# A change to a kernel

A Trainium2 kernel in raw Bass. Each change is traced through the code before it is run; then its result is given, and at the end why.

## The inputs

From the reference program:

~~~python
kernel_name = 'mk_early_fusion_embed_d1_tok_img768_r4_dbb2b8'
~~~

The reference program's inputs, by name, type and shape:

~~~text
x: float32 [32, 3, 84, 84]
x_txt: int32 [32, 128]
L0_tok_conv_w: float32 [192, 3, 16, 16]
L0_tok_conv_b: float32 [192]
L0_tok_wq: float32 [192, 192]
L0_tok_bq: float32 [192]
L0_tok_wk: float32 [192, 192]
L0_tok_bk: float32 [192]
L0_tok_wv: float32 [192, 192]
L0_tok_bv: float32 [192]
L0_tok_wo: float32 [192, 192]
L0_tok_bo: float32 [192]
L0_txt_quantum_params: float32 [8000, 3, 6, 2]
L0_txt_post_w: float32 [192, 6]
L0_txt_post_b: float32 [192]
L0_attn_w_qkv: float32 [192, 2304]
L0_attn_b_qkv: float32 [2304]
L0_attn_w_out: float32 [768, 192]
L0_attn_b_out: float32 [192]
L0_ffn_gate_w: float32 [192, 16]
L0_ffn_gate_b: float32 [16]
L0_ffn_bias: float32 [16]
L0_ffn_Wu: float32 [16, 192, 128]
L0_ffn_bu: float32 [16, 128]
L0_ffn_Wg: float32 [16, 192, 128]
L0_ffn_bg: float32 [16, 128]
L0_ffn_Wd: float32 [16, 128, 192]
L0_ffn_bd: float32 [16, 192]
L0_ffn_sWu: float32 [192, 128]
L0_ffn_sbu: float32 [128]
L0_ffn_sWg: float32 [192, 128]
L0_ffn_sbg: float32 [128]
L0_ffn_sWd: float32 [128, 192]
L0_ffn_sbd: float32 [192]
~~~

## The kernel

This version passes the check below. Parts that the changes do not touch are left out, as marked.

~~~python
from contextlib import ExitStack
import numpy as np
import concourse.bass as bass
from concourse import mybir
F32 = mybir.dt.float32
F32R = mybir.dt.float32r
BF16 = mybir.dt.bfloat16
I32 = mybir.dt.int32
U32 = mybir.dt.uint32
ALU = mybir.AluOpType
ACT = mybir.ActivationFunctionType
AX = mybir.AxisListType
ENG = mybir.EngineType
P = 128
NB = 32
BB = 4
TURNS = NB // BB
TXT = 128
IMG = 25
SLOT = 32
SEQ = TXT + IMG
SPAN = TXT + SLOT
TILES = BB + 1
D = 192
DB = D - P
PIX = 768
KP = PIX // P
HEADS, HD = 12, 16
HT = HEADS // 4
VD = HD + 1
QK = 768
KQ = QK // P
E, HID = 16, 128
ES = E + 1
G = 8
NQ = 6
FFPAD = TILES * P
STATES = 6
TWO_PI = 6.283185
CHUNKS = ((0, 8), (8, 16), (16, 32))
EARLY = 8
ROUND = 12582912.0
BIG = 3.0e38
SENTINEL, PICKED = -3.2e38, 3.2e38
EPS = 1e-5
RSQRT_MAGIC = float(0x5f3759df)
C1, S1, CP1, SP1, C2, S2, CP2, SP2, C3, S3 = [NQ * i for i in range(10)]
NTRIG = NQ * 10
GROUPS = 1
GT = TURNS // GROUPS
TPG = GT * TILES
TOPK = 4
GTOK = GT * BB * SEQ
CAP = GTOK + P
DUMMY = E * CAP
TRASH = DUMMY + P
XROWS = TRASH + GT * P * TOPK
BLOCKS = (GTOK * TOPK - E) // P + E
PAIRS = BLOCKS // 2
MAXDUM = 16
assert BLOCKS == 2 * PAIRS and BLOCKS - GTOK * TOPK // P <= MAXDUM
WCOL = P + 2 * DB
ROW = WCOL + 2 * E
NTOK = TURNS * TILES * P
YTRASH = NTOK * TOPK
YROWS = YTRASH + GROUPS * 2 * E * P
SLOTS_X, SLOTS_Y, SLOTS_T = 6, 4, 4
WA_H, WA_L, WB, WD_H, WD_L, WCOLS = 0, 256, 512, 768, 960, 1152
STAGE_COLS = 960
STAGES = 2
K_IOTA, K_VALID, K_TOK, K_PAD, K_BLK, K_MASK, K_END = np.cumsum([0, E, TILES, TILES, GT * TOPK, 2, BB]).tolist()
def order():
    image = {0: 0.88, 1: 3.74, 2: 5.13, 3: 5.45, 4: 6.12, 5: 7.5, "5b": 7.61, "5c": 7.73, "evT": 8.06, 6: 8.23, "embB": 8.86,
             7: 10.25, "embA": 10.44, 8: 10.79, 9: 11.17}
    attend = {0: 13.94, 1: 14.3, 2: 15.19, 3: 16.52, 4: 17.9, 5: 18.35, "5b": 20.58, 6: 21.52, 7: 21.72, 8: 24.24}
    route = {0: 24.44, 1: 25.44, 2: 26.28, "2b": 26.84, 3: 27.33, 4: 28.55, 5: 34.04, 6: 34.83, 7: 37.15}
    steps = [(10 * t + at, stage, i, t) for t in range(TURNS)
             for stage, ats in (("image", image), ("attend", attend), ("route", route)) for i, at in ats.items()]
    return [s[1:] for s in sorted(steps)]
ORDER = order()
SEQUENCE = [("shared", g, i) if kind == 0 else ("expert", g, i)
            for g in range(GROUPS) for kind, n in ((0, TPG // 2), (1, PAIRS)) for i in range(n)]
NPAIR = len(SEQUENCE)
LOADS = [sum(1 if SEQUENCE[p][0] == "shared" else 2 for p in range(q % SLOTS_X, q + 1, SLOTS_X)) for q in range(NPAIR)]
TILE_LOADS = [sum(1 if m % TILES < BB else BB for m in range(k % SLOTS_T, k + 1, SLOTS_T)) for k in range(TURNS * TILES)]
EXPERTS = [sum(s[0] == "expert" for s in SEQUENCE[:q]) for q in range(NPAIR + 1)]
FIRST_SUM = TPG // 2 + PAIRS + 6
EARLY_SUMS = (GROUPS - 1) * TPG
INIT_ROWS = 14 if GROUPS == 1 else 6
def lane(turn):
    return turn // GT * 2 + turn % 2
def nth(turn):
    return turn % GT // 2 + 1
class Chain:
    def __init__(self, eng, sem):
        self.eng, self.sem, self.n = eng, sem, 0
    def mark(self, ins):
        self.n += 1
        ins.then_inc(self.sem, 1)
    def wait(self):
        self.eng.wait_ge(self.sem, self.n)
    def link(self, ins):
        self.mark(ins)
        self.wait()
def early_fusion(nc, patches, tokens, conv_w, conv_b, wq, wk, wv, wo, tok_const, params, post_w,
# ... lines 106 to 108 left out
    with ctx:
        def sb(name, shape, dt=F32):
            return ctx.enter_context(nc.sbuf_tensor(name, shape, dt))
        def sem(name):
            return ctx.enter_context(nc.semaphore(name))
        bank = [ctx.enter_context(nc.psum_tensor(f"bank{i}", [P, 512], F32)) for i in range(8)]
        c0, c1, c2, a0, a1, a2, r0, r1 = bank
        xs = [nc.dram_tensor(f"xs{g}", (XROWS, ROW), F32, kind="Internal").ap() for g in range(GROUPS)]
        xd = nc.dram_tensor("xd", (NTOK, WCOL), F32, kind="Internal").ap()
        bugd = nc.dram_tensor("bugd", (2, ES, 2 * HID), F32, kind="Internal").ap()
        ytok = nc.dram_tensor("ytok", (YROWS, D), F32, kind="Internal").ap()
        p0 = ExitStack()
        def sb0(name, shape):
            return p0.enter_context(nc.sbuf_tensor(name, shape, F32))
        trig = sb0("trig", [P, NTRIG, NB])
        tables_of = []
        for i, (t0, t1) in enumerate(CHUNKS):
            n = t1 - t0
            shapes = dict(Mt=(6, NQ), AT=(3, NQ), AM=(6, NQ), PZ=(4,), TL=(4,), E01=(4,), E11=(4,), W4=(8, 4), PS=(2, 2, 2), PD=(2, 2, 2),
                          T1=(2, 2, 2), T2=(2, 2, 2), T3=(2, 2, 2), RR=(2, 2, 2), HH=(2, 2, 2), QX=(2,), QY=(2,), QZ=(2,), AA=(3, 3),
                          SM=(8,), ZV=(NQ,), XV=(NQ,), LS=(NQ, STATES, 4), KT=(NQ, 2, 4), TS=(STATES, 2, 4))
# ... lines 130 to 135 left out
        wkeep = sb("wkeep", [P, TURNS * TILES, ES])
        table = [sb(f"table{g}", [P, 4], I32) for g in range(GROUPS)]
        starts = [sb(f"starts{g}", [P, E], I32) for g in range(GROUPS)]
        h2 = sb("h2", [P, TURNS * TILES, D])
        kc = sb("kc", [P, K_END])
        spare = sb("spare", [P, 1])
        p1 = ExitStack()
        def sb1(name, shape, dt=F32):
            return p1.enter_context(nc.sbuf_tensor(name, shape, dt))
# ... lines 145 to 147 left out
        KB = DB + 1 + 2 * BB
# ... lines 149 to 153 left out
        MA, MB = sb1("MA", [P, D + 1]), sb1("MB", [DB + 1, D + 1])
        OA, OB = sb1("OA", [P, D]), sb1("OB", [DB + 1, D])
# ... lines 156 to 207 left out
        tokb = sb1("tokb", [P, TILES])
        slot_i = [sb1(f"slot_i{i}", [P, TILES, TOPK], I32) for i in range(2)]
        cnt = sb1("cnt", [P, E])
        nblk_i = sb1("nblk_i", [P, E], I32)
        nblk = sb1("nblk", [P, E])
# ... lines 213 to 217 left out
        XT, UG, Y, AT_ = bank[0:2], bank[2:4], bank[4:6], bank[6:8]
# ... lines 219 to 225 left out
        yidx = sb("yidx", [P, SLOTS_Y, 2], I32)
        yt = sb("yt", [P, SLOTS_T, TOPK, D])
        ot = sb("ot", [P, SLOTS_T, D])
        h2f = h2[:, :, :].rearrange("p t d -> p (t d)")
        stage = [h2f[:, (TURNS - 2) * TILES * D + i * STAGE_COLS:(TURNS - 2) * TILES * D + (i + 1) * STAGE_COLS] for i in range(STAGES)]
        BIGW = KQ * (D + 1)
# ... lines 232 to 237 left out
        names = """tokens_in patches_in conv_in proj_in ident_in loads_big txt_in gate_in consts_in init_out0 init_out1 bias_in
# ... lines 239 to 245 left out
            x2_done x2_act x2_dve gate_done lsub_ready lexp_ready keep_ready order_ready ksum_ready pos_done slot_ready rank_ready
            scattered0 scattered1 scattered2 scattered3 cnt_done table_ready
            xr_in0 xr_in1 xr_in2 xr_in3 xr_in4 xr_in5 xt_done high_ready low_ready lowB_ready ug_done sl_ready act_ready at_done ah_ready al_ready dn_done y0_ready y1_ready
            yidx_ready y_out0 y_out1 y_out2 y_out3 yt_clear yt_in0 yt_in1 yt_in2 yt_in3 sum_ready
            out_stored0 out_stored1 out_stored2 out_stored3""".split()
        S = {n: sem(n) for n in names}
        def at(eng, name, count):
            if count > 0:
                eng.wait_ge(S[name], count)
        block = ctx.enter_context(nc.Block())
        def chunks(width):
            step = STAGE_COLS // width
            return [(e, min(ES, e + step)) for e in range(0, ES, step)]
        UG_CHUNKS, WD_CHUNKS = chunks(HID), chunks(D)
        staged = [(kind, e0, e1) for kind in ("uA", "gA", "uB", "gB") for e0, e1 in UG_CHUNKS] \
            + [("d", e0, e1) for e0, e1 in WD_CHUNKS]
        WEIGHT_STEPS = {("image", k, t): 4 * (t - 3) + j for t in range(3, 7) for j, k in enumerate((1, 3, 6, 8))}
        def weights_of(kind, e0, e1):
            if kind == "d":
                return wx[:, e0:e1, WD_H:WD_H + D], wx[:, e0:e1, WD_L:WD_L + D]
            c = HID if kind[0] == "g" else 0
            if kind[1] == "A":
                return wx[:, e0:e1, WA_H + c:WA_H + c + HID], wx[:, e0:e1, WA_L + c:WA_L + c + HID]
            both = wx[:, e0:e1, WB + c:WB + c + HID]
            return both, wx[DB:P, e0:e1, WB + c:WB + c + HID]
        def run(eng, image, attend, route, weights=None):
            for stage_, step, turn in ORDER:
                (image if stage_ == "image" else attend if stage_ == "attend" else route)(step, turn)
                if weights and (stage_, step, turn) in WEIGHT_STEPS:
                    weights(WEIGHT_STEPS[stage_, step, turn])
        def tile_of(turn, t):
            return turn * TILES + t
        def circuit_consts(eng, own, chunk):
            T = tables_of[chunk]
            Mt, LS, TL, HH = (T[n] for n in ("Mt", "LS", "TL", "HH"))
            own.mark(eng.memset(Mt[:, 2, :, :], 1.0))
            own.mark(eng.memset(LS[:, 0, :, :, :], 0.0))
            own.mark(eng.memset(TL[:, 3, :], 1.0))
            own.mark(eng.memset(HH[:, :, :, :, :], 0.0))
# ... lines 285 to 298 left out
        def circuit(eng, own, chunk):
            T = tables_of[chunk]
            Mt, AT, AM, PZ, TL, E01, E11, W4, PS, PD, T1, T2, T3, RR, HH, QX, QY, QZ, AA, SM, ZV, XV, LS, KT, TS = T.values()
            def tt(out_, a, b, op):
                own.mark(eng.tensor_tensor(out_, a, b, op))
            def cp(out_, a):
                own.mark(eng.tensor_copy(out_, a))
# ... lines 306 to 310 left out
            X, Y, Z, X_, NY = (Mt[:, r, :, :] for r in (0, 1, 3, 4, 5))
            AX, AY, AZ = (AT[:, r, :, :] for r in range(3))
# ... lines 313 to 371 left out
            def transfer(j):
                tt(TS[:, :, :, :, :].rearrange("p v b s t -> p v b (s t)"),
                   KT[:, j, :, :, :].rearrange("p b s t -> p b (s t)").unsqueeze(1).to_broadcast([P, STATES, 2, 4 * n]),
                   LS[:, j - 1, :, :, :].rearrange("p v s t -> p v (s t)").unsqueeze(2).to_broadcast([P, STATES, 2, 4 * n]), mul)
            def gather_states(j):
                for q in range(2):
                    o = LS[:, j, :, 1:3, :] if q == 0 else LS[:, j, :, 0:4:3, :]
                    tt(o, TS[:, :, :, q, :], TS[:, :, :, 2 + q, :], add)
# ... lines 380 to 473 left out
        def _(sp):
            def load(dst, src, name):
                sp.dma_start(dst, src).then_inc(S[name], 16)
            def load_stage(i):
                kind, e0, e1 = staged[i]
                at(sp, "stage_free", i - STAGES + 1)
                src, width = {"uA": (wuA_in, HID), "gA": (wgA_in, HID), "uB": (wuB_in, HID), "gB": (wgB_in, HID),
                              "d": (wd, D)}[kind]
                load(stage[i % STAGES][:, 0:(e1 - e0) * width], src[:, e0 * width:e1 * width], f"stage{i % STAGES}_in")
# ... lines 483 to 508 left out
            load(bias_raw, bias2[:, 0:2 * HID], "bias_in")
            load(bdn[:, :], bias2[:, 2 * HID:], "bias_in")
            for g in range(GROUPS):
                load(xs[g][DUMMY:TRASH, :], init_in[g, 1], f"init_out{g}")
            def image_(s, turn):
                if s == 1 and turn + 1 < TURNS:
                    sp.wait_ge(S["conv_done"], turn + 1)
                    load(patch_sb[:, :, :], patches[turn + 1], "patches_in")
            def attend(s, turn):
                if s == 8:
                    sp.wait_ge(S["dup_ready"], turn + 1)
                    sp.dma_start(xd[turn * TILES * P:(turn + 1) * TILES * P, :].rearrange("(t p) c -> p t c", p=P),
                                 rowbuf[turn % 2][:, :, 0:WCOL]).then_inc(S[f"xd_out{turn}"], 16)
            def init_rows(g):
                sp.wait_ge(S["table_ready"], 2 * (g + 1))
                for e0 in range(0, E, 4):
                    _, rows = nc.values_load_multi_w_load_instructions(starts[g][0:1, e0:e0 + 4], engines=[ENG.SP],
                                                                       min_val=0, max_val=DUMMY - P)
                    for r in rows:
                        sp.dma_start(xs[g][bass.ds(r, P), :], init_in[g, 0]).then_inc(S[f"init_out{g}"], 16)
            def route(s, turn):
                if s == 7 and turn == GT - 1 and GROUPS > 1:
                    init_rows(0)
            def weights(i):
                if i == 0:
                    sp.wait_ge(S["bug_ready"], 1)
                    for k in range(2):
                        sp.dma_start(bugd[k], bug[k * SLOT:k * SLOT + ES, :].bitcast(F32)).then_inc(S["bug_out"], 16)
                if i + STAGES < len(staged):
                    load_stage(i + STAGES)
            def image(s, turn):
                image_(s, turn)
                if s == 7 and turn == 2:
                    sp.wait_ge(S["ev_ready"], TURNS)
                    for i in range(STAGES):
                        load_stage(i)
            run(sp, image, attend, route, weights)
            def load_pair(q):
                kind, g, i = SEQUENCE[q]
                m = q - SLOTS_X
                if q == 0:
                    sp.wait_ge(S["aout_done"], TILES * TURNS)
                    sp.wait_ge(S["x2n_act"], 3 * TURNS)
                    sp.wait_ge(S["x2n_dve"], 2 * TURNS)
                    sp.wait_ge(S["bug_out"], 32)
                    load(wb2[DB:DB + 2, :, :].bitcast(F32), bugd, "wb_in")
                if m >= 0:
                    sp.wait_ge(S["y0_ready"], m + 1)
                    sp.wait_ge(S["y1_ready"], m + 1)
                    at(sp, "yidx_ready", 2 * EXPERTS[m + 1])
                dst = xr[:, q % SLOTS_X, :, :]
                if kind == "shared":
                    for turn in sorted({(g * TPG + 2 * i + j) // TILES for j in range(2)}):
                        sp.wait_ge(S[f"xd_out{turn}"], 16)
                    t0 = (g * TPG + 2 * i) * P
                    sp.dma_start(dst[:, :, 0:WCOL], xd[t0:t0 + 2 * P, :].rearrange("(j p) c -> p j c", p=P)).then_inc(S[f"xr_in{q % SLOTS_X}"], 16)
                    return
                if i == 0:
                    sp.wait_ge(S["table_ready"], 2 * (g + 1))
                    sp.wait_ge(S[f"scattered{2 * g}"], 16 * TPG * TOPK // 2)
                    sp.wait_ge(S[f"scattered{2 * g + 1}"], 16 * TPG * TOPK // 2)
                    sp.wait_ge(S[f"init_out{g}"], 16 * (1 + E))
                _, regs = nc.values_load_multi_w_load_instructions(table[g][i:i + 1, 0:4], engines=[ENG.SP],
                                                                   min_val=0, max_val=DUMMY)
                for j in range(2):
                    sp.dma_start(dst[:, j, :], xs[g][bass.ds(regs[2 + j], P), :]).then_inc(S[f"xr_in{q % SLOTS_X}"], 16)
            loads_t = [0]
            def load_tile(k):
                g, t = k // TPG, k % TILES
                for slot in range(SLOTS_Y):
                    sp.wait_ge(S[f"y_out{slot}"], 32 * len(range(slot, PAIRS * (g + 1), SLOTS_Y)))
                sp.wait_ge(S["yt_clear"], 1)
                at(sp, "sum_ready", k - SLOTS_T + 1)
                dst = yt[:, k % SLOTS_T, :, :].rearrange("p r d -> p (r d)")
                src = ytok[k * P * TOPK:(k + 1) * P * TOPK, :].rearrange("(p r) d -> p (r d)", r=TOPK)
                if t < BB:
                    sp.dma_start(dst, src).then_inc(S[f"yt_in{k % SLOTS_T}"], 16)
                else:
                    for j in range(BB):
                        rows = slice(j * SLOT, j * SLOT + IMG)
                        sp.dma_start(dst[rows], src[rows]).then_inc(S[f"yt_in{k % SLOTS_T}"], 16)
            for q in range(NPAIR):
                if q == INIT_ROWS:
                    init_rows(GROUPS - 1)
                load_pair(q)
                k = q - FIRST_SUM
                if 0 <= k < EARLY_SUMS:
                    load_tile(k)
            for k in range(EARLY_SUMS, TURNS * TILES):
                load_tile(k)
            for slot in range(SLOTS_T):
                sp.wait_ge(S[f"out_stored{slot}"], 16 * TILE_LOADS[TURNS * TILES - SLOTS_T + slot])
        @block.gpsimd
        def _(pool):
            def gather(par, t0, t1, name):
                for t in range(t0, t1):
                    pool.indirect_dma_start(out=par[:, t - t0, :], out_offset=None, in_=params,
                                            in_offset=bass.IndirectOffsetOnAxis(ap=idx_sb[:, t:t + 1].bitcast(U32), axis=0))\
                        .then_inc(S[name], 16)
            own = Chain(pool, S["pool_own"])
            def tt(out_, a, b, op):
                own.mark(pool.tensor_tensor(out_, a, b, op))
# ... lines 611 to 628 left out
            def image(s, turn):
                return
            def attend(s, turn):
                return
            def route(s, turn):
                if s == 5:
                    pool.wait_ge(S["keep_ready"], turn + 1)
                    src = kpad[2 * (turn % 2)]
                    for n, shift in enumerate((1, 2, 4)):
                        dst = kpad[1 + 2 * (n % 2)]
                        tt(dst[:, :, 8:], src[:, :, 8:], src[:, :, 8 - shift:8 + E - shift], ALU.add)
                        own.wait()
                        src = dst
                    pool.tensor_tensor(kpad[3][:, :, 8:], src[:, :, 8:], src[:, :, 0:E], ALU.add).then_inc(S["rank_ready"], 1)
                    own.mark(pool.tensor_scalar(tokb[:, :], kc[:, K_TOK:K_PAD], float(turn * TILES * P * TOPK), None, ALU.add))
                    own.wait()
                    pool.wait_ge(S["rank_ready"], turn + 1)
                    if turn >= 2:
                        pool.wait_ge(S[f"scattered{lane(turn - 2)}"], 16 * TILES * TOPK * nth(turn - 2))
                    pool.tensor_tensor(rowbuf[turn % 2][:, :, WCOL + 1:ROW:2], kpad[3][:, :, 8:],
                                       tokb[:, :].unsqueeze(2).to_broadcast([P, TILES, E]), ALU.add).then_inc(S["order_ready"], 1)
                if s == 7:
                    pool.wait_ge(S["slot_ready"], turn + 1)
                    pool.wait_ge(S["order_ready"], turn + 1)
                    pool.wait_ge(S["dup_ready"], turn + 1)
                    for t in range(TILES):
                        for r in range(TOPK):
                            pool.indirect_dma_start(
                                out=xs[turn // GT], in_=rowbuf[turn % 2][:, t, :], in_offset=None,
                                out_offset=bass.IndirectOffsetOnAxis(ap=slot_i[turn % 2][:, t, r:r + 1].bitcast(U32), axis=0))\
                                .then_inc(S[f"scattered{lane(turn)}"], 16)
            run(pool, image, attend, route)
            pool.wait_ge(S["aout_done"], TILES * TURNS)
# ... lines 662 to 664 left out
            def scatter(q):
                kind, g, i = SEQUENCE[q]
                if kind == "shared":
                    return
                n = EXPERTS[q]
                pool.wait_ge(S["yidx_ready"], 2 * (n + 1))
                for j, name in enumerate(("y0_ready", "y1_ready")):
                    pool.wait_ge(S[name], q + 1)
                    pool.indirect_dma_start(
                        out=ytok, in_=ysb[:, n % SLOTS_Y, j, :], in_offset=None,
                        out_offset=bass.IndirectOffsetOnAxis(ap=yidx[:, n % SLOTS_Y, j:j + 1].bitcast(U32), axis=0))\
                        .then_inc(S[f"y_out{n % SLOTS_Y}"], 16)
# ... lines 677 to 679 left out
        def _(act):
            def copy(dst, src, name):
                nc.scalar.copy(dst, src).then_inc(S[name], 1)
            def sines(dst, src, raw, done):
                act.wait_ge(S[raw], 1)
                nc.scalar.activation(dst, src.rearrange("p (a t) -> p a t", t=dst.shape[2]), ACT.Sin, scale=TWO_PI)\
                  .then_inc(S[done], 1)
# ... lines 687 to 690 left out
            def normalize(dst, src, stat, tiles, done):
                for t in tiles:
                    nc.scalar.activation(dst[t], src[t], ACT.Identity, bias=stat["nmr"][:, t:t + 1], scale=stat["rstd"][:, t:t + 1])\
                      .then_inc(S[done], 1)
# ... lines 695 to 729 left out
            def attend(s, turn):
# ... lines 731 to 764 left out
                if s == 8:
                    act.wait_ge(S["nmr2_ready"], turn + 1)
                    if turn >= 2:
                        act.wait_ge(S[f"scattered{lane(turn - 2)}"], 16 * TILES * TOPK * nth(turn - 2))
                        act.wait_ge(S[f"xd_out{turn - 2}"], 16)
                    normalize([rowbuf[turn % 2][:, t, 0:D] for t in range(TILES)],
# ... lines 771 to 775 left out
            def route(s, turn):
                if s == 0:
                    act.wait_ge(S["x2_done"], 2 * turn + 1)
                    copy(x2A[:, 0:BB * TXT], r0[:, :], "x2_act")
                    copy(x2B[0:DB + 1, 0:BB * TXT], r1[0:DB + 1, :], "x2_act")
                if s == "2b":
                    act.wait_ge(S["lsub_ready"], turn + 1)
                    nc.scalar.activation(lg[:, :, :], lg[:, :, :], ACT.Exp).then_inc(S["lexp_ready"], 1)
            def weights(i):
                kind, e0, e1 = staged[i]
                if i == 0:
                    act.wait_ge(S["bias_in"], 32)
                    copy(bug[:, :], bias_raw, "stage_high")
                act.wait_ge(S[f"stage{i % STAGES}_in"], 16 * (i // STAGES + 1))
                width = D if kind == "d" else HID
                copy(weights_of(kind, e0, e1)[0], stage[i % STAGES][:, 0:(e1 - e0) * width].rearrange("p (e d) -> p e d", d=width),
                     "stage_high")
            run(act, image, attend, route, weights)
            def split_high(q):
                if q >= NPAIR:
                    return
                act.wait_ge(S["xt_done"], q + 1)
                at(act, "ug_done", q - 1)
                copy(hl_h[:, q % 2, :], XT[q % 2][:, :], "high_ready")
            def gate_act(q):
                act.wait_ge(S["ug_done"], q + 1)
                at(act, "act_ready", q - 1)
                nc.scalar.activation(glu[:, q % 2, :, :], UG[q % 2][:, :].rearrange("p (j n) -> p j n", j=2)[:, :, 0:HID], ACT.Silu)\
                  .then_inc(S["sl_ready"], 1)
            def act_high(q):
                act.wait_ge(S["at_done"], q + 1)
                at(act, "dn_done", 2 * (q - 1))
                if SEQUENCE[q][0] == "shared":
                    copy(wt[:, q % 2, :], AT_[q % 2][0:ES, 2 * P:4 * P], "wt_ready")
                copy(a_h[:, q % 2, :], AT_[q % 2][:, 0:2 * P], "ah_ready")
            def weigh(q):
                kind, g, i = SEQUENCE[q]
                if kind == "shared":
                    return
                n = EXPERTS[q]
                _, regs = nc.values_load_multi_w_load_instructions(
                    table[g][i:i + 1, 0:4], engines=[ENG.Activation], min_val=0, max_val=E - 1,
                    skip_runtime_bounds_check_because="the table's first two numbers are kept within the experts when it is made")
                act.wait_ge(S["dn_done"], 2 * q + 1)
                at(act, f"y_out{n % SLOTS_Y}", 32 * (n // SLOTS_Y))
                w = xr[:, q % SLOTS_X, 0, WCOL:ROW].rearrange("p (e k) -> p e k", k=2)[:, bass.ds(regs[0], 1), 0]
                nc.scalar.activation(ysb[:, n % SLOTS_Y, 0, :], Y[0][:, 0:D], ACT.Copy, scale=w).then_inc(S["y0_ready"], 1)
            def store_tile(k):
                turn, t = k // TILES, k % TILES
                act.wait_ge(S["sum_ready"], k + 1)
                if t < BB:
                    act.dma_start(out[turn * BB + t, IMG:SEQ, :], ot[:, k % SLOTS_T, :]).then_inc(S[f"out_stored{k % SLOTS_T}"], 16)
                else:
                    for j in range(BB):
                        act.dma_start(out[turn * BB + j, 0:IMG, :], ot[j * SLOT:j * SLOT + IMG, k % SLOTS_T, :])\
                            .then_inc(S[f"out_stored{k % SLOTS_T}"], 16)
            def low_weights(e):
                copy(wb2[0:DB, e, :], wx[0:DB, e, WB:WB + 2 * HID], "wb_ready")
            split_high(0)
            low_weights(E)
            for q in range(NPAIR + 1):
                if q < E:
                    low_weights(q)
                if q:
                    act_high(q - 1)
                split_high(q + 1)
                if q < NPAIR:
                    gate_act(q)
                if q:
                    weigh(q - 1)
                k = q - FIRST_SUM - 1
                if 0 <= k < EARLY_SUMS:
                    store_tile(k)
            for k in range(EARLY_SUMS, TURNS * TILES):
                store_tile(k)
        @block.vector
        def _(dve):
            v = nc.vector
            own = Chain(dve, S["dve_own"])
            def copy(dst, src, name):
                v.tensor_copy(dst, src).then_inc(S[name], 1)
            def carry_wait():
                own.mark(v.memset(spare[:, :], 0.0))
            def ln_stats(src, stat, t):
                own.mark(v.bn_stats(stat["stats"][:, t, :], src))
# ... lines 861 to 878 left out
            def normalize(dst, src, stat, tiles, done):
                for t in tiles:
                    v.tensor_scalar(dst[t], src[t], stat["mv"][:, t, 0:1], stat["rstd"][:, t:t + 1],
                                    ALU.subtract, ALU.mult).then_inc(S[done], 1)
# ... lines 883 to 901 left out
            def products(first):
                if first:
                    dve.wait_ge(S["mm_big"], 2)
                    v.tensor_copy(MA[:, :], a0[:, 0:D + 1]).then_inc(S["products_ready"], 1)
                    v.tensor_copy(MB[:, :], a1[0:DB + 1, 0:D + 1]).then_inc(S["products_ready"], 1)
                    return
                dve.wait_ge(S["mm_big"], 4)
                v.tensor_copy(OA[:, :], r0[:, 0:D]).then_inc(S["products_ready"], 1)
                own.link(v.tensor_copy(OB[:, :], r1[0:DB + 1, 0:D]))
                v.tensor_tensor(OB[DB:DB + 1, :], OB[DB:DB + 1, :], bo_sb[DB:DB + 1, :], ALU.add).then_inc(S["products_ready"], 1)
            def image(s, turn):
                if s == 3 and turn == 0:
                    for _ in first_circuit:
                        pass
# ... lines 916 to 972 left out
            def attend(s, turn):
# ... lines 974 to 1019 left out
                if s == 8:
                    dve.wait_ge(S["nmr2_ready"], turn + 1)
                    if turn >= 2:
                        dve.wait_ge(S[f"scattered{lane(turn - 2)}"], 16 * TILES * TOPK * nth(turn - 2))
                        dve.wait_ge(S[f"xd_out{turn - 2}"], 16)
                    normalize([rowbuf[turn % 2][:, t, 0:D] for t in range(TILES)],
                              [h2[:, tile_of(turn, t), :] for t in range(TILES)], ln[1], (3, 4), "x2n_dve")
            def route(s, turn):
                if s == 1:
                    dve.wait_ge(S["x2_done"], 2 * turn + 2)
                    copy(x2A[:, BB * TXT:FFPAD], r0[:, 0:P], "x2_dve")
                    copy(x2B[0:DB + 1, BB * TXT:FFPAD], r1[0:DB + 1, 0:P], "x2_dve")
                if s == "2b":
                    dve.wait_ge(S["gate_done"], turn + 1)
                    lp = r0[:, 0:TILES * E].rearrange("p (t e) -> p t e", t=TILES)
                    own.link(v.tensor_reduce(lmax[:, :], lp, AX.X, ALU.max))
                    v.tensor_tensor(lg[:, :, :], lp, lmax[:, :].unsqueeze(2).to_broadcast([P, TILES, E]), ALU.subtract)\
                     .then_inc(S["lsub_ready"], 1)
                if s == 3:
                    dve.wait_ge(S["lexp_ready"], turn + 1)
                    own.link(v.tensor_reduce(lsum[:, :], lg[:, :, :], AX.X, ALU.add))
                    own.link(v.reciprocal(lsum[:, :], lsum[:, :]))
                    own.link(v.tensor_tensor(score[:, :, :], lg[:, :, :], lsum[:, :].unsqueeze(2).to_broadcast([P, TILES, E]), ALU.mult))
                    own.link(v.tensor_tensor(sbias[:, :, 0:E], score[:, :, :],
                                             bias_sb[:, :].unsqueeze(1).to_broadcast([P, TILES, E]), ALU.add))
                    own.mark(v.tensor_tensor(gsum[:, :, 0:G], groups[:, :, :, 0], groups[:, :, :, 1], ALU.add))
                    own.wait()
                    top4(gsum, G)
                    kept = keep[:, :, 0:G].unsqueeze(3).to_broadcast([P, TILES, G, 2])
                    own.mark(v.tensor_tensor(groups, groups, kept, ALU.mult))
                    own.link(v.tensor_scalar(drop[:, :, :], keep[:, :, 0:G], BIG, -BIG, ALU.mult, ALU.add))
                    own.mark(v.tensor_tensor(groups, groups, drop[:, :, :].unsqueeze(3).to_broadcast([P, TILES, G, 2]), ALU.add))
                if s == 4:
                    own.wait()
                    top4(sbias, E)
                    at(dve, "order_ready", turn - 1)
                    valid = kc[:, K_VALID:K_TOK].unsqueeze(2).to_broadcast([P, TILES, E])
                    own.mark(v.tensor_tensor(kpad[2 * (turn % 2)][:, :, 8:], keep[:, :, :], valid, ALU.mult))
                    own.link(v.tensor_tensor(keep_b[:, :, :], keep[:, :, :], valid, ALU.mult))
                    own.mark(v.scalar_tensor_tensor(out=wkeep[:, turn * TILES:(turn + 1) * TILES, 0:E], in0=score[:, :, :], scalar=2.5,
                                                    in1=keep[:, :, :], op0=ALU.mult, op1=ALU.mult))
                    v.scalar_tensor_tensor(out=rowbuf[turn % 2][:, :, WCOL:ROW:2], in0=score[:, :, :], scalar=2.5, in1=keep[:, :, :],
                                           op0=ALU.mult, op1=ALU.mult).then_inc(S["keep_ready"], 1)
                if s == 5:
                    now, nxt = ksum[turn % 2], ksum[(turn + 1) % 2]
                    own.link(v.tensor_reduce(kturn[:, :], kpad[2 * (turn % 2)][:, :, 8:].rearrange("p t e -> p e t"), AX.X, ALU.add))
                    if turn % GT:
                        v.tensor_tensor(nxt[:, :], now[:, :], kturn[:, :], ALU.add).then_inc(S["ksum_ready"], 1)
                    else:
                        v.tensor_copy(nxt[:, :], kturn[:, :]).then_inc(S["ksum_ready"], 1)
                if s == 6:
                    dve.wait_ge(S["pos_done"], turn + 1)
                    if turn >= 2:
                        dve.wait_ge(S[f"scattered{lane(turn - 2)}"], 16 * TILES * TOPK * nth(turn - 2))
                    own.link(v.tensor_tensor(slotv[:, :, :], r1[:, 0:TILES * E].rearrange("p (t e) -> p t e", t=TILES),
                                             kc[:, K_IOTA:K_VALID].unsqueeze(1).to_broadcast([P, TILES, E]), ALU.add))
                    own.link(v.tensor_tensor(slotv[:, :, :], slotv[:, :, :], kpad[2 * (turn % 2)][:, :, 8:], ALU.mult))
                    carry_wait()
                    for t in range(TILES):
                        own.mark(v.max(top8[:, t, :], slotv[:, t, :]))
                    own.wait()
                    pads = kc[:, K_PAD + (turn % GT) * TOPK:K_PAD + (turn % GT + 1) * TOPK]
                    own.link(v.tensor_tensor(top8[:, BB, 0:TOPK], top8[:, BB, 0:TOPK], pads, ALU.add))
                    v.tensor_scalar(slot_i[turn % 2][:, :, :], top8[:, :, 0:TOPK], -1.0, None, ALU.add).then_inc(S["slot_ready"], 1)
                if s == 7 and turn % GT == GT - 1:
                    tables(turn // GT)
            def tables(g):
                dve.wait_ge(S["cnt_done"], g + 1)
                own.link(v.tensor_copy(cnt[:, :], r0[:, 0:E]))
                own.mark(v.scalar_tensor_tensor(out=starts[g][:, :], in0=kc[:, K_IOTA:K_VALID], scalar=-1.0, in1=cnt[:, :],
                                                op0=ALU.add, op1=ALU.add))
                own.link(v.tensor_scalar(nblk_i[:, :], cnt[:, :], float(P - 1), None, ALU.add))
                own.link(v.tensor_scalar(nblk_i[:, :], nblk_i[:, :], 7, None, ALU.logical_shift_right))
                own.mark(v.tensor_copy(nblk[:, :], nblk_i[:, :]))
                own.link(v.tensor_copy(scan[0][:, 8:], nblk_i[:, :]))
                for n, shift in enumerate((1, 2, 4, 8)):
                    src, dst = scan[n % 2], scan[1 - n % 2]
                    own.link(v.tensor_tensor(dst[:, 8:], src[:, 8:], src[:, 8 - shift:8 + E - shift], ALU.add))
                ends = scan[0][:, 8:]
                two = lambda ap: ap.unsqueeze(1).to_broadcast([P, 2, E])
                block_no = kc[:, K_BLK:K_MASK]
                own.link(v.tensor_tensor(cmpb, block_no.unsqueeze(2).to_broadcast([P, 2, E]), two(ends), ALU.is_ge))
                own.mark(v.tensor_tensor(cmpn, cmpb, two(nblk[:, :]), ALU.mult))
                own.link(v.tensor_reduce(t2[0], cmpb, AX.X, ALU.add))
                own.link(v.tensor_reduce(t2[1], cmpn, AX.X, ALU.add))
                own.mark(v.tensor_tensor(t2[2], block_no, t2[1], ALU.subtract))
                own.mark(v.tensor_scalar(t2[3], cmpb[:, :, E - 1], -1.0, 1.0, ALU.mult, ALU.add))
                own.wait()
                own.mark(v.scalar_tensor_tensor(out=t2[4], in0=t2[2], scalar=-float(E), in1=cmpb[:, :, E - 1],
                                                op0=ALU.add, op1=ALU.mult))
                own.mark(v.scalar_tensor_tensor(out=t2[5], in0=t2[2], scalar=float(P), in1=t2[3],
                                                op0=ALU.mult, op1=ALU.mult))
                own.wait()
                v.tensor_tensor(table[g][:, 0:2], t2[0], t2[4], ALU.add).then_inc(S["table_ready"], 1)
                v.scalar_tensor_tensor(out=table[g][:, 2:4], in0=t2[0], scalar=float(CAP), in1=t2[5],
                                       op0=ALU.mult, op1=ALU.add).then_inc(S["table_ready"], 1)
            def weights(i):
                kind, e0, e1 = staged[i]
                if i == 0:
                    dve.wait_ge(S["stage_high"], 1)
                    dve.wait_ge(S["bias_in"], 32)
                    low = slice(SLOT, 2 * SLOT)
                    v.tensor_tensor(bug[low, :], bias_raw[low, :], bug[low, :].bitcast(F32), ALU.subtract).then_inc(S["bug_ready"], 1)
                dve.wait_ge(S["stage_high"], i + 2)
                width = D if kind == "d" else HID
                raw = stage[i % STAGES][:, 0:(e1 - e0) * width].rearrange("p (e d) -> p e d", d=width)
                high, low = weights_of(kind, e0, e1)
                if kind[1:] == "B":
                    v.tensor_tensor(low, raw[DB:P], low.bitcast(F32), ALU.subtract).then_inc(S["stage_free"], 1)
                else:
                    v.tensor_tensor(low, raw, high.bitcast(F32), ALU.subtract).then_inc(S["stage_free"], 1)
            run(dve, image, attend, route, weights)
            def split_low(q):
                if q >= NPAIR:
                    return
                dve.wait_ge(S["high_ready"], q + 1)
                at(dve, "ug_done", q - 1)
                if q == 0:
                    own.link(v.memset(hl_l[DB:DB + 2, :, 2 * P:4 * P].bitcast(F32), 1.0))
                for part, done in ((np.s_[:, 0:2 * P], "low_ready"), (np.s_[0:DB, 2 * P:4 * P], "lowB_ready")):
                    rows, cols = part
                    v.tensor_tensor(hl_l[rows, q % 2, cols], XT[q % 2][rows, cols], hl_h[rows, q % 2, cols].bitcast(F32), ALU.subtract)\
                     .then_inc(S[done], 1)
            def gated(q):
                dve.wait_ge(S["sl_ready"], q + 1)
                at(dve, "at_done", q - 1)
                v.tensor_tensor(act_t[:, q % 2, :, :], UG[q % 2][:, :].rearrange("p (j n) -> p j n", j=2)[:, :, HID:2 * HID],
                                glu[:, q % 2, :, :], ALU.mult).then_inc(S["act_ready"], 1)
            def act_low(q):
                dve.wait_ge(S["ah_ready"], q + 1)
                at(dve, "dn_done", 2 * (q - 1))
                v.tensor_tensor(a_l[:, q % 2, :], AT_[q % 2][:, 0:2 * P], a_h[:, q % 2, :].bitcast(F32), ALU.subtract).then_inc(S["al_ready"], 1)
            def weigh(q):
                kind, g, i = SEQUENCE[q]
                if kind == "shared":
                    for j, name in enumerate(("y0_ready", "y1_ready")):
                        dve.wait_ge(S["dn_done"], 2 * q + j + 1)
                        sum_ = h2[:, g * TPG + 2 * i + j, :]
                        v.tensor_tensor(sum_, Y[j][:, 0:D], sum_, ALU.add).then_inc(S[name], 1)
                    return
# ... lines 1160 to 1170 left out
            def add_up(k):
                dve.wait_ge(S[f"yt_in{k % SLOTS_T}"], 16 * TILE_LOADS[k])
                if k >= SLOTS_T:
                    dve.wait_ge(S[f"out_stored{k % SLOTS_T}"], 16 * TILE_LOADS[k - SLOTS_T])
                rows, o = yt[:, k % SLOTS_T, :, :], ot[:, k % SLOTS_T, :]
                own.link(v.tensor_tensor(rows[:, 0:2, :], rows[:, 0:2, :], rows[:, 2:4, :], ALU.add))
                own.link(v.tensor_tensor(o, rows[:, 0, :], rows[:, 1, :], ALU.add))
                v.tensor_tensor(o, o, h2[:, k, :], ALU.add).then_inc(S["sum_ready"], 1)
# ... lines 1179 to 1193 left out
        def _(pe):
            mm = nc.tensor.matmul
            def tr(dst, src):
                return nc.tensor.transpose(dst, src, ident[:, :])
            def big_products(first):
                x, y = (a0, a1) if first else (r0, r1)
                w1 = D + 1 if first else D
                pe.wait_ge(S["loads_big"], 48 if first else 80)
                l = wbig[0].rearrange("p (k n) -> p k n", k=KQ)
                r = wbig[1][:, 0:KQ * w1].rearrange("p (k n) -> p k n", k=KQ)
                for b, lo, hi in ((x, 0, P), (y, P, D + 1)):
                    for k in range(KQ):
                        ins = mm(b[0:hi - lo, 0:w1], l[:, k, lo:hi], r[:, k, :], start=(k == 0), stop=(k == KQ - 1))
                    ins.then_inc(S["mm_big"], 1)
# ... lines 1208 to 1340 left out
            def route(s, turn):
                x = rowbuf[turn % 2]
                if s == 0:
                    pe.wait_ge(S["x2n_act"], 3 * turn + 3)
                    pe.wait_ge(S["x2n_dve"], 2 * turn + 2)
                    at(pe, "lsub_ready", turn)
                    at(pe, "slot_ready", turn)
                    for t in range(BB):
                        tr(r0[:, t * P:(t + 1) * P], x[:, t, 0:P])
                        ins = tr(r1[0:DB + 1, t * P:(t + 1) * P], x[:, t, P - 1:D])
                    ins.then_inc(S["x2_done"], 1)
                if s == 1:
                    pe.wait_ge(S["x2_act"], 2 * turn + 2)
                    tr(r0[:, 0:P], x[:, BB, 0:P])
                    tr(r1[0:DB + 1, 0:P], x[:, BB, P - 1:D]).then_inc(S["x2_done"], 1)
                if s in (2, "2b"):
                    if s == 2:
                        pe.wait_ge(S["x2_dve"], 2 * turn + 2)
                        mm(r0[:, 0:TILES * E], ones[:, :], gbias[:, :].unsqueeze(1).to_broadcast([P, TILES, E]), start=True, stop=False)
                    for t in range(3) if s == 2 else range(3, TILES):
                        c = slice(t * P, (t + 1) * P)
                        mm(r0[:, t * E:(t + 1) * E], x2A[:, c], gwA[:, :], start=False, stop=False)
                        ins = mm(r0[:, t * E:(t + 1) * E], x2B[0:DB + 1, c], gwB[:, :], start=False, stop=(t == TILES - 1))
                    if s == "2b":
                        ins.then_inc(S["gate_done"], 1)
                if s == 5:
                    pe.wait_ge(S["keep_ready"], turn + 1)
                    first = turn % GT == 0
                    mm(r1[:, 0:TILES * E], tri_b[:, :], keep_b[:, :, :].rearrange("p t e -> p (t e)"), start=True, stop=False)
                    for t in range(TILES - 1):
                        n = TILES - 1 - t
                        ins = mm(r1[:, (t + 1) * E:TILES * E], ones_b[:, :], keep_b[:, t, :].unsqueeze(1).to_broadcast([P, n, E]),
                                 start=False, stop=(first and t == TILES - 2))
                    if not first:
                        at(pe, "ksum_ready", turn)
                        ins = mm(r1[:, 0:TILES * E], ones_b[:, :], ksum[turn % 2][:, :].unsqueeze(1).to_broadcast([P, TILES, E]),
                                 start=False, stop=True)
                    ins.then_inc(S["pos_done"], 1)
                    if turn % GT == GT - 1:
                        pe.wait_ge(S["ksum_ready"], turn + 1)
                        mm(r0[:, 0:E], ones_b[:, :], ksum[(turn + 1) % 2][:, :], start=True, stop=True)\
                            .then_inc(S["cnt_done"], 1)
            run(pe, image, attend, route)
            def turn_rows(q):
                if q >= NPAIR:
                    return
                pe.wait_ge(S[f"xr_in{q % SLOTS_X}"], 16 * LOADS[q])
                at(pe, "lowB_ready", q - 1)
                for j in range(2):
                    tr(XT[q % 2][:, j * P:(j + 1) * P], xr[:, q % SLOTS_X, j, 0:P])
                    ins = tr(XT[q % 2][:, (2 + j) * P:(3 + j) * P], xr[:, q % SLOTS_X, j, P:2 * P])
                ins.then_inc(S["xt_done"], 1)
            def weights_at(q):
                kind, g, i = SEQUENCE[q]
                if kind == "shared":
                    return [lambda a, b: wx[:, E, a:b]] * 2, [wb2[:, E, :]] * 2
                _, regs = nc.values_load_multi_w_load_instructions(
                    table[g][i:i + 1, 0:4], engines=[ENG.PE], min_val=0, max_val=E - 1,
                    skip_runtime_bounds_check_because="the table's first two numbers are kept within the experts when it is made")
                part = lambda r: lambda a, b: wx[:, bass.ds(r, 1), a:b].rearrange("p e n -> p (e n)")
                return [part(regs[j]) for j in range(2)], [wb2[:, bass.ds(regs[j], 1), :].rearrange("p e n -> p (e n)") for j in range(2)]
            def up_gate(q, w, w2):
                shared = SEQUENCE[q][0] == "shared"
                if q == 0:
                    pe.wait_ge(S["wb_in"], 16)
                pe.wait_ge(S["wb_ready"], 1 if shared else ES)
                pe.wait_ge(S["high_ready"], q + 1)
                at(pe, "act_ready", q - 1)
                high, low = hl_h[:, q % 2, :], hl_l[:, q % 2, :]
                for j in range(2):
                    o = UG[q % 2][:, j * 2 * HID:(j + 1) * 2 * HID]
                    A, B = slice(j * P, (j + 1) * P), slice((2 + j) * P, (3 + j) * P)
# ... lines 1413 to 1420 left out
            def turn_act(q):
                pe.wait_ge(S["act_ready"], q + 1)
                at(pe, "al_ready", q - 1)
                for j in range(2):
                    ins = tr(AT_[q % 2][:, j * P:(j + 1) * P], act_t[:, q % 2, j, :])
                kind, g, i = SEQUENCE[q]
                if kind == "shared":
                    for j in range(2):
                        ins = tr(AT_[q % 2][0:ES, (2 + j) * P:(3 + j) * P], wkeep[:, g * TPG + 2 * i + j, :])
                ins.then_inc(S["at_done"], 1)
            def down(q, w, w2):
                shared = SEQUENCE[q][0] == "shared"
                pe.wait_ge(S["ah_ready"], q + 1)
                pe.wait_ge(S["al_ready"], q + 1)
                for j, name in enumerate(("y0_ready", "y1_ready")):
                    at(pe, name, q)
                    o, c = Y[j][:, 0:D], slice(j * P, (j + 1) * P)
                    if shared:
                        mm(o, wt[:, q % 2, c], bdn[0:ES, :], start=True, stop=False)
                    mm(o, a_h[:, q % 2, c], w[j](WD_H, WD_L), start=not shared, stop=False)
                    mm(o, a_l[:, q % 2, c], w[j](WD_H, WD_L), start=False, stop=False)
                    mm(o, a_h[:, q % 2, c], w[j](WD_L, WCOLS), start=False, stop=True).then_inc(S["dn_done"], 1)
# ... lines 1443 to 1455 left out
_ORDER = ["patches", "tokens", "conv_w", "conv_b", "wq", "wk", "wv", "wo", "tok_const", "params", "post_w",
          "wq_big", "wk_big", "wv_big", "wout_big", "bout_big", "gate_w", "gate_b", "bias",
          "wuA_in", "wuB_in", "wgA_in", "wgB_in", "wd", "bias2", "consts", "tri_in", "init_in", "ident_in"]
def kernel(**inputs):
# ... lines 1460 to 1463 left out
    def stack(w, b):
        return np.concatenate([w, b[None]], 0)
# ... lines 1466 to 1469 left out
    def heads(w, b, extra_row):
        full = stack(w.T, b).reshape(D + 1, HEADS, HD)
        out = np.zeros((D + 1 + 2 * BB, HEADS, 32), f)
        out[:D + 1, :, :HD] = full
        for i in range(BB):
            out[D + 1 + extra_row + i, :, HD + i] = 1.0
        return out.reshape(D + 1 + 2 * BB, HT * P)
# ... lines 1477 to 1482 left out
    def rows(w, n):
        return np.ascontiguousarray(w.reshape(n, P, -1).transpose(1, 0, 2).reshape(P, -1))
    qkv, bqkv = a["L0_attn_w_qkv"], a["L0_attn_b_qkv"]
    big = [rows(stack(qkv[:, i * QK:(i + 1) * QK], bqkv[i * QK:(i + 1) * QK]).T, KQ) for i in range(3)]
    def experts(w, shared):
        return np.concatenate([w, shared[None]], 0)
    wu, wg, wd = (experts(a[f"L0_ffn_W{n}"], a[f"L0_ffn_sW{n}"]) for n in "ugd")
    bu, bg, bd = (experts(a[f"L0_ffn_b{n}"], a[f"L0_ffn_sb{n}"]) for n in "ugd")
    def by_block(w):
        rows_ = w.transpose(1, 0, 2).reshape(D, ES * HID)
        return rows_[:P], np.concatenate([rows_[P:], rows_[P:]], 0)
# ... lines 1494 to 1500 left out
    consts[pad_row, K_VALID + BB] = 0.0
    consts[:, K_TOK:K_PAD] = (np.arange(TILES)[None] * P + part[:, None]) * TOPK - 1
    for t in range(GT):
        rows_ = TRASH + (t * P + part[:, None]) * TOPK + np.arange(TOPK)[None] + 1
# ... lines 1505 to 1539 left out
    for name in _ORDER:
        arr = np.ascontiguousarray(arrays[name])
        feed[f"in_{name}_dram"] = arr
        args.append(nc.dram_tensor(f"in_{name}_dram", arr.shape, mybir.dt.from_np(arr.dtype), kind="ExternalInput").ap())
    args.append(nc.dram_tensor("out_0_dram", (NB, SEQ, D), F32, kind="ExternalOutput").ap())
# ... lines 1545 to 1548 left out
~~~

## The check

Each version is built for the chip and then run in the instruction-level simulator with its race detector on. The run must end, and the outputs must be finite and agree with the reference within bounds. A version can fail by a data race, a semaphore race, a deadlock, NaN or inf, wrong values, a read of memory that it has not written, or a refusal by the build. The simulator fills memory that was never written with NaN and refuses most reads of bytes that still belong to an earlier tile.

## Change 1, to the kernel above

~~~diff
--- before.py
+++ after.py
@@ -46,7 +46,7 @@
 RSQRT_MAGIC = float(0x5f3759df)
 C1, S1, CP1, SP1, C2, S2, CP2, SP2, C3, S3 = [NQ * i for i in range(10)]
 NTRIG = NQ * 10
-GROUPS = 1
+GROUPS = 2
 GT = TURNS // GROUPS
 TPG = GT * TILES
 TOPK = 4
@@ -521,14 +521,15 @@
                                  rowbuf[turn % 2][:, :, 0:WCOL]).then_inc(S[f"xd_out{turn}"], 16)
             def init_rows(g):
                 sp.wait_ge(S["table_ready"], 2 * (g + 1))
+                for k in range(2):
+                    sp.wait_ge(S[f"scattered{2 * g + k}"], 16 * TPG * TOPK // 2)
                 for e0 in range(0, E, 4):
                     _, rows = nc.values_load_multi_w_load_instructions(starts[g][0:1, e0:e0 + 4], engines=[ENG.SP],
                                                                        min_val=0, max_val=DUMMY - P)
                     for r in rows:
                         sp.dma_start(xs[g][bass.ds(r, P), :], init_in[g, 0]).then_inc(S[f"init_out{g}"], 16)
             def route(s, turn):
-                if s == 7 and turn == GT - 1 and GROUPS > 1:
-                    init_rows(0)
+                return
             def weights(i):
                 if i == 0:
                     sp.wait_ge(S["bug_ready"], 1)
@@ -565,8 +566,6 @@
                     return
                 if i == 0:
                     sp.wait_ge(S["table_ready"], 2 * (g + 1))
-                    sp.wait_ge(S[f"scattered{2 * g}"], 16 * TPG * TOPK // 2)
-                    sp.wait_ge(S[f"scattered{2 * g + 1}"], 16 * TPG * TOPK // 2)
                     sp.wait_ge(S[f"init_out{g}"], 16 * (1 + E))
                 _, regs = nc.values_load_multi_w_load_instructions(table[g][i:i + 1, 0:4], engines=[ENG.SP],
                                                                    min_val=0, max_val=DUMMY)
@@ -588,8 +587,9 @@
                         rows = slice(j * SLOT, j * SLOT + IMG)
                         sp.dma_start(dst[rows], src[rows]).then_inc(S[f"yt_in{k % SLOTS_T}"], 16)
             for q in range(NPAIR):
-                if q == INIT_ROWS:
-                    init_rows(GROUPS - 1)
+                kind, g, i = SEQUENCE[q]
+                if kind == "shared" and i == INIT_ROWS:
+                    init_rows(g)
                 load_pair(q)
                 k = q - FIRST_SUM
                 if 0 <= k < EARLY_SUMS:
@@ -1069,6 +1069,9 @@
                         v.tensor_copy(nxt[:, :], kturn[:, :]).then_inc(S["ksum_ready"], 1)
                 if s == 6:
                     dve.wait_ge(S["pos_done"], turn + 1)
+                    if turn % GT == GT - 1:
+                        dve.wait_ge(S["cnt_done"], turn // GT + 1)
+                        own.mark(v.tensor_copy(cnt[:, :], r0[:, 0:E]))
                     if turn >= 2:
                         dve.wait_ge(S[f"scattered{lane(turn - 2)}"], 16 * TILES * TOPK * nth(turn - 2))
                     own.link(v.tensor_tensor(slotv[:, :, :], r1[:, 0:TILES * E].rearrange("p (t e) -> p t e", t=TILES),
@@ -1084,8 +1087,6 @@
                 if s == 7 and turn % GT == GT - 1:
                     tables(turn // GT)
             def tables(g):
-                dve.wait_ge(S["cnt_done"], g + 1)
-                own.link(v.tensor_copy(cnt[:, :], r0[:, 0:E]))
                 own.mark(v.scalar_tensor_tensor(out=starts[g][:, :], in0=kc[:, K_IOTA:K_VALID], scalar=-1.0, in1=cnt[:, :],
                                                 op0=ALU.add, op1=ALU.add))
                 own.link(v.tensor_scalar(nblk_i[:, :], cnt[:, :], float(P - 1), None, ALU.add))
~~~

### Trace

1. Hunks in order.
 - `GROUPS = 2`: alters every derived count, and adds `xs1`, `table1` and `starts1`.
 - `init_rows`: gains waits on `scattered{2g}` and `scattered{2g+1}`. SP's `route` becomes empty.
 - `load_pair`: loses those two scattered waits at `i == 0`.
 - SP pair loop: calls `init_rows(g)` at shared index `INIT_ROWS`.
 - DVE route step 6: waits `cnt_done` and copies `r0[:, 0:E]` to `cnt`.
 - `tables`: loses that wait and copy.

2. Constants.
 - GT=4, TPG=20, GTOK=4·4·153=2448, CAP=2576.
 - DUMMY=41216, TRASH=41344, XROWS=43392.
 - BLOCKS=(9792−16)//128+16=92 and PAIRS=46. The assert asks 92=2·46 and 92−76=16≤16, so it holds.
 - Real blocks number at least 77, so at most 15 are dummies and the dummy's expert number stays within 0..14.
 - The largest start is 15·2576+2448=41088, equal to `DUMMY - P`, so the bound on the loaded register holds.
 - `table[g][i:i+1]` reaches row 45 of 128.
 - NPAIR=112, FIRST_SUM=62, EARLY_SUMS=20, INIT_ROWS=6.
 - SBUF gains 80 bytes for the second table and starts and loses 64 in `kc`, so growth is tiny.

3. Do scattered counts still match? `lane(turn)` gives 0,1,0,1,2,3,2,3. Each turn issues 5·4 DMAs of 16, which is 320, and a lane has two turns, 640. `16 * TPG * TOPK // 2` is 640. For rowbuf reuse, turn 4 waits `scattered0` ≥ 320·nth(2)=640, turn 5 waits `scattered1` ≥ 640, and turn 6 waits `scattered2` ≥ 320. All match, and each lane has one turn in flight, because turn 2's normalize waits on turn 0's scatters.

4. Where does `init_rows` run? Group 0's shared pairs are q=0..9, its experts 10..55. Group 1's shared pairs are 56..65, its experts 66..111. `i == 6` is met at q=6 and q=62, both before the expert `i == 0` at 10 and 66. The removed scattered waits were therefore already passed by the same SP queue. `init_out{g}` gets one DUMMY load and 16 row loads, so the wait for 16·17=272 is exact. Rows written are e·CAP+cnt for 128 rows, ending at most at (e+1)·CAP, so neither the next expert's rows nor DUMMY rows are hit.

5. Could the new waits hang SP? At q=6 it needs `table_ready` ≥ 2 and lanes 0 and 1 at 640. These come from DVE and Pool `run` loops. SP has finished its own `run`, including `xd_out` stores and weight loads, so those loops need nothing later from SP. At q=62 it needs `table_ready` ≥ 4 and lanes 2 and 3, from turns 4 to 7 of the same loops. No cycle.

6. Is `r0` safe at a group boundary now? PE at step 5 of turn 3 writes `mm(r0[:, 0:E], ...)` and increments `cnt_done` to 1. ORDER places route 0 of turn 4 at 64.44, before route 6 of turn 3 at 64.83. PE's route 0 of turn 4 has `at(pe, "slot_ready", turn)`, value 4, and only DVE's step 6 of turn 3 brings that value. The copy from `r0` is marked before `own.link(... slotv ...)`, whose wait covers it, and `slot_ready` rises after. So PE cannot overwrite or collide with the bank during the read. A copy left in `tables`, at 67.15, would have come after `slot_ready`; the hunk moves it ahead.

7. Does the earlier `cnt_done` wait close a cycle? PE's count matmul waits `ksum_ready` ≥ 4, which DVE raises in step 5 at 64.04, before its step 6. PE issues the matmul at step 5, before it blocks on `slot_ready`. At turn 7 the values are `ksum_ready` 8 and `cnt_done` 2. No cycle appears. Attend and image bodies are partly left out and were not changed.

8. `cnt` and `ksum` reuse. `tables(0)` at 67.15 reads `cnt` with marked instructions whose waits pass before turn 7 writes `cnt` again. Readers in `tables` see the copy because later `own.link`s waited on its mark. Turn 4 writes `ksum[1]`, last read by PE for `pos_done` 4, which DVE has waited on. Turn 5 writes `ksum[0]`, read by the count matmul, closed by `cnt_done` 1. Turn 4 takes the `tensor_copy` branch, and PE skips the `ksum` matmul with `stop` on t=3.

9. Reuse in `tables(1)`. `scan`, `t2` and `nblk` are rewritten. The last readers of `t2` in `tables(0)` mark only `table_ready`, but four turns of marked DVE work with waits lie between, and the Trainium skill's PSUM page calls VectorE's queue strict FIFO. `table` and `starts` are per group, so SP, PE and ACT reading group 0 are not disturbed.

10. Early sums. `load_tile(0)` at q=62 waits `y_out` counts of 12, 12, 11 and 11 times 32. Does group 1's n=46, slot 2, confuse the wait for 352? ACT's `weigh` waits `y_out2` ≥ 32·11 before writing `ysb` for n=46, and Pool waits `y0_ready` before scattering, so it adds only after 352. `load_pair(62)` already needs pair 56 done, so group 0's outputs have been produced. `load_tile(4)` at q=66 needs `sum_ready` 1, and pairs through 66 are loaded by then. The DVE loop that calls `add_up` is left out; ACT stores k at q=63+k, compatible with that.

11. Do group 0's `ytok` reads meet group 1's scatters? Token rows are `turn * TILES * P * TOPK` based, so group 0 covers 0..10239 and group 1 starts at 10240. Tile 19 ends at 20·512=10240. Bytes are disjoint. Each group has its own 2·E·P trash rows by YROWS; the array `init_in` is built in left-out lines of `kernel`.

12. Mixed sequence. Shared pair 56 follows expert 55. Its load writes `xr` columns 0:WCOL after `y0_ready`, `y1_ready` and `yidx_ready` of pair 50. `hl_l`'s ones rows, memset once at q=0, are untouched by `[0:DB, 2P:4P]`. `wt` is rewritten after `dn_done` 2(q−1) and read after `ah_ready`, which follows it on ACT. `LOADS` counts one or two DMAs per kind, so `xr_in` totals are exact.

13. Weighing. No printed line fails. The riskiest new access is the DVE read of `r0[:, 0:E]` at turn 3, closed by `cnt_done` before it and by PE's `slot_ready` wait after it. Next is the `ytok` overlap of groups, closed by disjoint rows. Residual risk lies in unseen lines: constants, DVE's pair loop and bodies of `weigh`. The forecast is a pass.

Verdict before the run: it passes the check (chance of passing: 77 in 100).

### Result

The version deadlocked.

~~~text
DeadlockException: Deadlock detected!
simulate(): machine quiescent with 5 timeline(s) still parked — deadlock:
  Core 0: ACT waits for PE, PE waits for ACT.
  Core 0: ACT is stuck at I-8198 (EventSemaphore, just before kernel.py:803): ug_done (Sem218) is 10 and must be >= 11. PE I-20130 (Matmult, kernel.py:1420) would add 1, but comes 18 instructions after I-20068, where PE is stuck; 101 more instructions would add to it.
  Core 0: PE is stuck at I-20068 (EventSemaphore, just before kernel.py:1414): wb_ready (Sem180) is 12 and must be >= 17. ACT I-8200 (TensorCopy, kernel.py:682) would add 1, but comes 2 instructions after I-8198, where ACT is stuck; 4 more instructions would add to it.
  Core 0: DVE is stuck at I-13349 (EventSemaphore, just before kernel.py:1147): sl_ready (Sem219) is 10 and must be >= 11. ACT I-8199 (Activation, kernel.py:803) would add 1, but comes 1 instruction after I-8198, where ACT is stuck; 101 more instructions would add to it.
  Core 0: PL is stuck at I-6634 (EventSemaphore, just before kernel.py:673): yidx_ready (Sem227) is 0 and must be >= 2. DVE I-13374 (TensorCopy, kernel.py:1168) would add 1, but comes 13 instructions after I-13349, where DVE is stuck; 183 more instructions would add to it.
  Core 0: SP is stuck at I-663 (EventSemaphore, just before kernel.py:570): y0_ready (Sem225) is 9 and must be >= 10. ACT I-8228 (Activation, kernel.py:822) would add 1, but comes 11 instructions after I-8198, where ACT is stuck; 102 more instructions would add to it.
~~~

## Trying a fix

PE has `wb_ready` at 12 and needs 17; ACT has `ug_done` at 10 and needs 11. With `GROUPS = 2`, the first expert pair is q=10, where `up_gate` waits for `ES`=17 weight copies. ACT issues `low_weights(E)` before its loop and one copy per index after that, so 1+11=12 precede `gate_act(10)`. That call waits for PE's pair 10, and the five missing copies lie behind it: a cycle. With one group the first expert was q=20, after all 17. The line `GROUPS = 2` set it off; DVE, Pool and SP are held behind the pair. With the copies on ACT and the pairs in this order, a repair must put every copy before `gate_act(10)`. Lowering PE's count would let it read unwritten `wb2` columns; two copies per ACT iteration keep the interleaving and both waits. `INIT_ROWS`, the similar schedule position, is already 6.

~~~diff
--- before.py
+++ after.py
@@ -835,6 +835,6 @@
             low_weights(E)
             for q in range(NPAIR + 1):
-                if q < E:
-                    low_weights(q)
+                for e in range(2 * q, min(E, 2 * q + 2)):
+                    low_weights(e)
                 if q:
                     act_high(q - 1)
~~~

The new ranges name experts 0 to 15 once each and finish at q=7, so `wb_ready` reaches 17 before ACT waits in `gate_act(10)`. The copies depend on weights staged before the pair loop, and every one writes its own slice of `wb2`, so no new buffer or count is needed. What remains is a second fault hidden behind pair 10, likely in the group change, early sums or left-out DVE loop; the printed counts for those hold. Chance of passing: 83 in 100.

The patched version passed the check.

The run confirms that no deadlock or other fault that the check catches is left; the patched version was not run on a chip. The patch cures the fault: PE still waits for all `ES` copies, and ACT now issues them by iteration 7. It gives up part of the spreading over early shared pairs. All copies could instead stand before the pair loop, with no interleaving left. Speed was not timed.

## Why change 1 failed

The deciding rule comes from the code and the message: a wait cannot pass when the increments it needs are queued behind a wait that it blocks. A chip would hang too, since its engines wait on the same semaphores. The Trainium skill's page on debugging hangs lists unsatisfiable semaphore waits as a cause.

The trace in hindsight. No step visited `wb_ready`. Step 2 computed the derived counts, and step 4 wrote "Group 0's shared pairs are q=0..9, its experts 10..55", but the new first expert index was compared only with SP's waits.

Step 12, "Mixed sequence", checked `xr`, `hl_l`, `wt` and `LOADS` and passed over the weights. Two printed lines would have shown the fault: `if q < E:` with `low_weights(q)` under it. Together with the `low_weights(E)` before the loop they give q + 2 copies after the copy of iteration q while q < E, to be set against PE's `ES` at the first expert pair.

Steps 5 and 7 looked for a cycle around SP's and DVE's new waits. Those findings hold, but the pair loop of ACT and PE was never run by hand. Step 13's "No printed line fails" was false: it named unseen lines as the residual risk, while the fault was in print.

Step 9 leaned partly on VectorE's strict FIFO, which gives issue order and does not prove completion.

To carry over. When a constant changes how many iterations precede the first use of a resource, recompute the count that every producer spread over those iterations has reached by then, and set it against the count for which the consumer waits. Here that is `wb_ready` at the first expert pair.
